# A change to a kernel

A Trainium2 kernel in raw Bass. Each change is traced through the code before it is run; then its result is given, and at the end why.

## The inputs

From the reference program:

~~~python
kernel_name = 'mk_seq_preln_d1_jaxref_r4_1837bf'
_drawn_inputs = setup_inputs
def setup_inputs(seed: int=0):
    np.random.seed(seed)
    _w = jnp.asarray
    def _L0_attn_setup():
        import jax, jax.numpy as jnp
        import numpy as np
        MAX_WAVELENGTH = 10000.0
        NEG_INF = -1000000000.0
        def apply_rope(x):
            S, D = (x.shape[1], x.shape[-1])
            inv_freq = 1.0 / MAX_WAVELENGTH ** (jnp.arange(0, D, 2, dtype=jnp.float32) / D)
            t = jnp.arange(S, dtype=jnp.float32)[:, None] * inv_freq[None, :]
            emb = jnp.concatenate([t, t], axis=-1)
            cos = jnp.cos(emb)[None, :, None, :].astype(x.dtype)
            sin = jnp.sin(emb)[None, :, None, :].astype(x.dtype)
            x1, x2 = jnp.split(x, 2, axis=-1)
            rotated = jnp.concatenate([-x2, x1], axis=-1)
            return x * cos + rotated * sin
        key = jax.random.key(seed)
        k1, k2, k3 = jax.random.split(key, 3)
        B, S, dim = (2, 512, 256)
        x = jax.random.normal(k1, (B, S, dim), dtype=jnp.float32)
        w_qkv = jax.random.normal(k2, (dim, 3 * dim), dtype=jnp.float32) * dim ** (-0.5)
        w_proj = jax.random.normal(k3, (dim, dim), dtype=jnp.float32) * dim ** (-0.5)
        b_proj = jnp.zeros((dim,), dtype=jnp.float32)
        return {'x': x, 'w_qkv': w_qkv, 'w_proj': w_proj, 'b_proj': b_proj}
    _L0_attn_in = _L0_attn_setup()
    def _L0_ffn_setup():
        import jax, jax.numpy as jnp
        import numpy as np
        INPUT_SIZE = 256
        OUTPUT_SIZE = 256
        key = jax.random.key(seed)
        kx, kt, kp, ktn, kpn = jax.random.split(key, 5)
        x = jax.random.normal(kx, (8, 512, INPUT_SIZE), dtype=jnp.float32)
        theta = jax.random.normal(kt, (INPUT_SIZE, OUTPUT_SIZE), dtype=jnp.float32) * 0.02
        phi = jax.random.normal(kp, (INPUT_SIZE, OUTPUT_SIZE), dtype=jnp.float32) * 0.02
        theta_noise = jax.random.normal(ktn, (INPUT_SIZE, OUTPUT_SIZE), dtype=jnp.float32) * 0.01
        phi_noise = jax.random.normal(kpn, (INPUT_SIZE, OUTPUT_SIZE), dtype=jnp.float32) * 0.01
        return {'x': x, 'theta': theta, 'phi': phi, 'theta_noise': theta_noise, 'phi_noise': phi_noise}
    _L0_ffn_in = _L0_ffn_setup()
    _d = {'L0_attn_x': _L0_attn_in['x'], 'L0_attn_w_qkv': _L0_attn_in['w_qkv'], 'L0_attn_w_proj': _L0_attn_in['w_proj'], 'L0_attn_b_proj': _L0_attn_in['b_proj'], 'L0_ffn_theta': _L0_ffn_in['theta'], 'L0_ffn_phi': _L0_ffn_in['phi'], 'L0_ffn_theta_noise': _L0_ffn_in['theta_noise'], 'L0_ffn_phi_noise': _L0_ffn_in['phi_noise']}
    _x0 = _d['L0_attn_x']
    _d['L0_attn_x'] = jax.random.normal(jax.random.fold_in(jax.random.key(seed), 1), (4, 2048, 256), dtype=_x0.dtype)
    del _x0
    return _d
def setup_inputs(seed=0):
    import zlib
    import numpy as np
    out = dict(_drawn_inputs(seed))
    spreads = {'L0_attn_b_proj': (0.0, 0.1)}
    factors = {'L0_ffn_theta': 8.0, 'L0_ffn_theta_noise': 8.0}
    for name, (base, spread) in spreads.items():
        noise = np.random.default_rng([zlib.crc32(name.encode()), seed]).standard_normal(out[name].shape)
        drawn = base * np.exp(spread * noise) if base else spread * noise
        out[name] = jnp.asarray(drawn.astype(out[name].dtype))
    for name, factor in factors.items():
        out[name] = (out[name] * factor).astype(out[name].dtype)
    return out
~~~

## The kernel

This version passes the check below. Parts that the changes do not touch are left out, as marked.

~~~python
from contextlib import ExitStack
import numpy as np
import concourse.bass as bass
from concourse import mybir
from concourse.alu_op_type import AluOpType as ALU
ACT = mybir.ActivationFunctionType
AX = mybir.AxisListType
F32 = mybir.dt.float32
BF16 = mybir.dt.bfloat16
P = 128
BATCH, SEQ, DIM, HEADS = 4, 2048, 256, 16
HD = DIM // HEADS
HG = 4
GROUPS = HEADS // HG
UNITS = BATCH * GROUPS
PAIRS = UNITS // 2
KT = DIM // P
SPAN = 512
SPANS = SEQ // SPAN
SUB = SPAN // P
TILES = SEQ // P
BLOCKS = BATCH * SPANS
VW = 32
VC = HD + 1
EPS = 1e-5
NEG = -1e30
Q_PARTS = (0, 0, 0, 1, 1, 2)
K_PARTS = (0, 1, 2, 0, 1, 0)
SLOTS = len(Q_PARTS)
SPLIT_ROWS = SLOTS * HD
MAX_PARTS = 3
ROWS = SPLIT_ROWS + MAX_PARTS
STEPS = [(t, j) for t in range(SPANS) for j in range(SUB * (t + 1))]
NSTEP = len(STEPS)
RING = 3
PROBS = 4
VALUES = 2
ROPE_OPS = 7
SPLIT_OPS = 5
STAT_OPS = 9
ROOT_OPS = 5
ANGLE_OPS = 10
LOADS = 2 * SLOTS * 16
def first_column(s):
    t, j = STEPS[s]
    return max(0, P * (j - SUB * t))
def width(s):
    return SPAN - first_column(s)
WORK = [sum(width(i) for i in range(s)) for s in range(NSTEP + 1)]
SPAN_AT = [WORK[STEPS.index((t, 0))] / WORK[NSTEP] for t in range(SPANS)]
def together(j):
    return max(1, SUB // (j + 1)) if j < 2 else 1
def maxima(t):
    out = []
    for j in range(SUB):
        for h in range(HG):
            out += [(SUB * t + j, h, 1, c) for c in range(t)]
            if h % together(j) == together(j) - 1:
                out.append((SUB * t + j, h + 1 - together(j), together(j), t))
    return out
def max_width(tile, c):
    return SPAN if c < tile // SUB else P * (tile % SUB + 1)
MAX_LEAD = 0.56
QK_LEAD = 0.5
X_LEAD = 0.1
V_LEAD = 0.5
SLACK = 0.2
PATIENCE = 0.1
TRIG_AT = 2.0
COARSE = ("max", "turn", "scores")
TURN_COST = 0.1
MAX_FIRST = 0.0
HOLD = 1.0
MAX_SLACK = 0.1
def finish_set(n):
    return n % 2 if n >= BLOCKS - SPANS else 0
def same_set(n):
    before = [m for m in range(n) if finish_set(m) == finish_set(n)]
    return len(before), before[-1] if before else None
def plan():
    jobs, banked = {}, {}
    def job(name, engine, took, at, after=(), lag=None):
        lag = {"PE": 0.2, "ACT": 0.13, "DVE": 0.14, "POOL": 0.17}[engine] if lag is None else lag
        jobs[name] = (engine, took, at, [a for a in after if a in jobs], lag)
    def with_bank(name, last, engine, took, at, after=()):
        banked[name] = ("out", last)
        job(("out", last), engine, took, at, [last, *after])
    order_max = before_max = before_qk = before_score = before_values = None
    def begun(at):
        u = int(at // 1)
        return ("scores", u, max(s for s in range(NSTEP) if WORK[s] <= (at - u) * WORK[NSTEP]), 0)
# ... lines 92 to 108 left out
    for at, kind, u, c in sorted(todo):
        if kind == "x":
            n = u
            unit = GROUPS * (n // SPANS)
            job(("xload", n), "SP", 0.1, at, [("xt", n - 2, 1)], 4.2)
            job(("stats", n), "DVE", 2.1, at, [("xload", n), ("apply", n - 2), begun(at - SLACK)])
            job(("dev", n), "POOL", 2.0, at, [("stats", n), ("apply", n - 1)])
            job(("apply", n), "DVE", 1.4, at, [("dev", n)])
# ... lines 117 to 119 left out
        elif kind == "qk":
# ... lines 121 to 124 left out
                job(("qk", u, c, k), "PE", 0.86, at - HOLD * k, [("out", ("xt", n, k)), before_qk, ("rope", *ago, 1), begun(at - SLACK)])
                before_qk = ("qk", u, c, k)
            with_bank(("qk", u, c, 0), ("qk", u, c, 1), "ACT", 0.5, at, [("rope", *ago, 1)])
            job(("rot", u, c), "SP", 0.3, at, [("out", ("qk", u, c, 1)), ("rope", *ago, 1)], 2.4)
            last = ((i - 1) // SPANS, (i - 1) % SPANS)
            for n in range(ROPE_OPS):
                after = [("out", ("qk", u, c, 1)), ("rope", u, c, n - 1), ("rope", *last, ROPE_OPS - 1)]
# ... lines 132 to 134 left out
                    job(("rope", u, c, n), "DVE", 0.68, at, after)
                else:
                    job(("rope", u, c, n), "POOL", 0.7 if n in (3, 5) else 1.28, at, after)
            job(("keep", u, c), "SP", 0.1, at, [("rope", u, c, ROPE_OPS - 1), ("fetch", *ago)], 2.4)
            job(("fetch", u, c), "SP", 1.0, at, [("keep", u, c), ("scores", u - 2, NSTEP - 1, 1)], 4.0)
        elif kind == "v":
            n = SPANS * (u // 2) + c
            for j in range(SUB):
                job(("v", u, c, j), "PE", 0.43, at - HOLD * (j > 0), [("out", ("xt", n, 1)), ("v", u, c, j - 1), begun(at - SLACK)])
            with_bank(("v", u, c, 0), ("v", u, c, SUB - 1), "ACT", 0.5, at)
        elif kind == "max":
# ... lines 146 to 152 left out
                with_bank(name, name, "DVE", 0.07 + wide / 970, at + step * done / total)
                before_max, done = name, done + wide
            job(("rowmax", u, c), "DVE", 0.25, at, [("out", before_max)])
            job(("split", u, c), "POOL", 1.3, at - 0.2, [("rowmax", u, c)])
            job(("turn", u, c), "PE", 0.1, at - 0.2, [("split", u, c)])
            with_bank(("turn", u, c), ("turn", u, c), "DVE", 0.2, at)
            job(("rows", u, c), "SP", 0.3, at, [("out", ("turn", u, c))], 2.4)
        elif kind == "trig":
            job(("trig",), "SP", 0.6, at, [begun(at - SLACK)], 5.0)
            for n in range(ANGLE_OPS):
                job(("angle", n), "DVE", 1.3, at, [("trig",), ("angle", n - 1)])
            for k in range(KT):
                job(("sin", k), "ACT", 2.0, at, [("angle", ANGLE_OPS - 1), ("sin", k - 1)])
        elif kind == "finish":
            n = u
            unit, t = GROUPS * (n // SPANS) + GROUPS - 1, n % SPANS
            prev = same_set(n)[1]
            free = [("qk", UNITS - 1, SPANS - 1, KT - 1), ("v", PAIRS - 1, SPANS - 1, SUB - 1)] if finish_set(n) else []
            job(("den", n), "SP", 0.1, at, [("store", unit, t), ("keepinv", prev), ("den", n - 1), begun(at - SLACK)], 2.2)
            job(("heads", n), "SP", 0.2, at, [("store", unit, t), ("wave", prev, SUB - 1), ("sin", KT - 1), ("heads", n - 1), *free], 2.5)
            job(("x3", n), "SP", 0.1, at, [("final", prev), ("x3", n - 1), begun(at - SLACK), *free], 4.2)
            job(("bias", n), "POOL", 1.3, at, [("x3", n), ("bias", n - 1)])
            job(("invert", n), "DVE", 0.5, at, [("den", n), ("invert", n - 1)])
            job(("keepinv", n), "SP", 0.1, at, [("invert", n), ("keepinv", n - 1)], 2.2)
            job(("inverse", n), "SP", 0.2, at, [("keepinv", n), ("add", prev), ("inverse", n - 1), *free], 2.5)
            job(("scale", n), "DVE", 1.25, at, [("heads", n), ("inverse", n), ("scale", n - 1)])
            for a in range(2):
                job(("proj", n, a), "PE", 8 * 4 * DIM / 2 / 2400, at + 0.1, [("scale", n), ("proj", n, a - 1), ("proj", n - 1, 1)])
# ... lines 181 to 192 left out
                    job(("power", n, j // 2), "POOL", 1.35, at + 0.2 + 0.05 * j, [("out", ("wave", n, j)), ("power", n - 1, 1)])
            job(("modulus", n), "ACT", 3.5, at + 0.4, [("power", n, 1), ("modulus", n - 1)])
            job(("add", n), "POOL", 2.5, at + 0.4, [("modulus", n), ("add", n - 1)])
            job(("final", n), "SP", 0.1, at + 0.4, [("add", n), ("final", n - 1)], 3.0)
        else:
            t = c
            for j in range(SUB * (t + 1)):
# ... lines 200 to 217 left out
                         ("out", ("v", u // 2, t, SUB - 1))])
                    before_values = ("values", u, first)
            job(("lift", u, t), "ACT", 0.6, at - 0.1, [before_values])
            job(("store", u, t), "SP", 0.1, at, [("lift", u, t)], 2.4)
    left = {name: len(j[3]) for name, j in jobs.items()}
    follow, ready_at = {}, {}
    for name, j in jobs.items():
# ... lines 225 to 228 left out
    free = dict.fromkeys(engines, 0.0)
    out = {e: [] for e in engines}
    ends, line = {}, {"ACT": [], "DVE": []}
    held, bank, prior = [None] * RING, {}, {}
    exact = None
    for name, n in left.items():
        if n == 0:
            ready_at[name] = 0.0
            ready[jobs[name][0]].append(name)
    def choice(e):
        found = []
        for name in ready[e]:
            at = ready_at[name]
            if name in banked:
                if all(o and o not in ends for o in held):
                    continue
                at = max(at, min(ends.get(o, 0.0) for o in held if not o or o in ends))
            if name[0] == "out" and line[e][0] != name:
                continue
            change = e == "PE" and exact == (name[0] in COARSE)
            found.append((max(at, free[e]) + TURN_COST * change, jobs[name][2], name))
        if not found:
            return None
        soon = min(found)[0] + PATIENCE
        return min((f for f in found if f[0] <= soon), key=lambda f: f[1])
    while any(ready.values()):
        start, _, name, e = min((*c, e) for e in engines if (c := choice(e)))
        _, took, _, _, lag = jobs[name]
        if e == "PE":
            exact = name[0] not in COARSE
        ready[e].remove(name)
        out[e].append(name)
        free[e] = start + took
# ... lines 262 to 277 left out
ORDER, BANK, PRIOR, READER, ENDS = plan()
NUMBER = {}
for _e in ("ACT", "DVE"):
    NUMBER |= {item: n for n, item in enumerate(name for name in ORDER["PE"] if READER.get(name) == _e)}
def layer_kernel(nc, x, w_qk, w_v, w_proj, b_proj, theta, phi, theta_noise, phi_noise, cosines, sines,
# ... lines 283 to 288 left out
    with ExitStack() as ctx:
        def sb(name, shape, dt=F32):
            return ctx.enter_context(nc.sbuf_tensor(name, shape, dt))
        def sem(name):
            return ctx.enter_context(nc.semaphore(name))
        banks = ctx.enter_context(nc.psum_tensor("banks", [P, 8, 512], F32))
# ... lines 295 to 298 left out
        stack_q = [sb(f"stack_q{n}", [P, SPANS, HG, SPAN], BF16) for n in range(2)]
        stack_k = [sb(f"stack_k{n}", [P, SPANS, HG, SPAN], BF16) for n in range(2)]
        v_one = [sb(f"v_one{n}", [P, TILES, 2 * HG, VC]) for n in range(2)]
        probs = sb("probs", [P, PROBS, HG, SPAN])
        wqk = sb("wqk", [P, GROUPS, KT, P])
# ... lines 304 to 306 left out
        rot = sb("rot", [P, 2, SPAN])
# ... lines 308 to 327 left out
        cos_t = sb("cos_t", [P, SEQ])
        sin_t = sb("sin_t", [P, SEQ])
        wave = sb("wave", [P, KT, 2 * DIM])
# ... lines 331 to 350 left out
        scores_pair = [banks[:, 0:2, :], banks[:, 2:4, :]]
        ring = psum[4:4 + RING]
        out_bank = psum[7]
        s_wqk = sem("query_key_weights_loaded")
        s_wv = sem("value_weights_loaded")
        s_tables = sem("rotation_tables_loaded")
        s_corner = sem("diagonal_mask_loaded")
        s_ones = sem("ones_loaded")
        s_trig_in = sem("trig_loaded")
# ... lines 360 to 386 left out
        s_fetch = [sem(f"slots_loaded{n}") for n in range(2)]
# ... lines 388 to 398 left out
        s_emptied = {"ACT": sem("bank_emptied_by_scalar"), "DVE": sem("bank_emptied_by_vector")}
        def filled(engine, item):
            engine.wait_ge(s_filled[READER[item]], NUMBER[item] + 1)
        def emptied(engine, item):
            engine.wait_ge(s_emptied[READER[item]], NUMBER[item] + 1)
        def rope(engine, ops, u, c, n):
            i = SPANS * u + c
            span = slice(c * SPAN, (c + 1) * SPAN)
            if ROPE_OPS * i + n:
                engine.wait_ge(s_rope, ROPE_OPS * i + n)
            if n == 0:
                emptied(engine, ("qk", u, c, 1))
                if i == 0:
                    engine.wait_ge(s_tables, 32)
                ins = ops.tensor_tensor(turned[:, :], raw[:, i % 2, :], cos_t[:, span], ALU.mult)
            elif n == 1:
                engine.wait_ge(s_rot[i % 2], 64 * (i // 2 + 1))
                ins = ops.tensor_tensor(crossed[:, :], rot[:, i % 2, :], sin_t[:, span], ALU.mult)
            elif n == 2:
                ins = ops.tensor_tensor(turned[:, :], turned[:, :], crossed[:, :], ALU.add)
            elif n == 3:
                if i >= 2:
                    engine.wait_ge(s_keep[i % 2], 16 * (i // 2))
                ins = ops.tensor_copy(parts[:, i % 2, 0, :], turned[:, :])
            elif n == 4:
# ... lines 424 to 429 left out
        with nc.Block() as block:
            @block.sync
            def _(sp):
                def load_block(n):
                    if n >= 2:
                        filled(sp, ("xt", n - 2, KT - 1))
                    sp.dma_start(xin[:, n % 2, :, :], x_v[n]).then_inc(s_xin[n % 2], 16)
                def swap_halves(u, c):
                    i = SPANS * u + c
                    emptied(sp, ("qk", u, c, 1))
                    if i >= 2:
                        sp.wait_ge(s_rope, ROPE_OPS * (i - 2) + 2)
                    for at in range(0, P, P // 2):
                        for own, other in ((at, at + 32), (at + 32, at)):
                            sp.dma_start(rot[own:own + 32, i % 2, :], raw[other:other + 32, i % 2, :]).then_inc(s_rot[i % 2], 16)
                def keep_parts(u, c):
                    i = SPANS * u + c
                    sp.wait_ge(s_rope, ROPE_OPS * (i + 1))
                    if i >= 2:
                        sp.wait_ge(s_fetch[i % 2], LOADS * (i // 2))
                    sp.dma_start(split[i % 2].rearrange("m r n -> r m n"), parts[:, i % 2, :, :]).then_inc(s_keep[i % 2], 16)
                def fetch_slots(u, c):
                    i = SPANS * u + c
                    sp.wait_ge(s_keep[i % 2], 16 * (i // 2 + 1))
                    if u >= 2:
                        sp.wait_ge(s_scores, 2 * NSTEP * (u - 1))
                    for side, (tile, which) in enumerate(((stack_q, Q_PARTS), (stack_k, K_PARTS))):
                        for slot, part in enumerate(which):
                            rows = split[i % 2, part, side * P // 2:(side + 1) * P // 2, :]
                            sp.dma_start(tile[u % 2][slot * HD:(slot + 1) * HD, c, :, :],
                                         rows.rearrange("(d h) n -> d h n", h=HG)).then_inc(s_fetch[i % 2], 16)
                def lay_rows(u, t):
                    i = SPANS * u + t
                    emptied(sp, ("turn", u, t))
                    if u >= 2:
                        sp.wait_ge(s_scores, 2 * NSTEP * (u - 1))
                    count = HG * SUB
                    for m in range(MAX_PARTS):
                        to = stack_q[u % 2][SPLIT_ROWS + m:SPLIT_ROWS + m + 1, t, :, :]
                        sp.dma_start(to.rearrange("m h (j n) -> m (h j) n", j=SUB),
                                     max_t[m * count:(m + 1) * count, i % 2, :]).then_inc(s_rows[i % 2], 16)
                def store_sums(u, t):
                    i = SPANS * u + t
                    sp.wait_ge(s_lift, i + 1)
                    sp.dma_start(sums_v[(u // GROUPS) * SPANS + t, u % GROUPS, :, :], o_raw[:, i % 2, :]).then_inc(s_ostore[i % 2], 16)
                def load_late():
                    for src, dst, half in ((theta, trig_a, 0), (phi, trig_a, 1), (theta_noise, trig_b, 0), (phi_noise, trig_b, 1)):
                        view = dst.rearrange("p (k s n) -> p k s n", k=KT, s=2)[:, :, half, :]
                        sp.dma_start(view, src.rearrange("(k p) n -> p k n", p=P)).then_inc(s_trig_in, 16)
                    sp.dma_start(wproj[:, :, :], w_proj.rearrange("(k p) n -> p k n", p=P)).then_inc(s_late, 16)
                    sp.dma_start(bias[:, :], b_proj.rearrange("(a n) -> a n", a=1).to_broadcast([P, DIM])).then_inc(s_late, 16)
                def sums_stored(n):
                    i = SPANS * (GROUPS * (n // SPANS) + GROUPS - 1) + n % SPANS
                    sp.wait_ge(s_ostore[i % 2], 16 * (i // 2 + 1))
                def take_late(n):
                    if finish_set(n):
                        filled(sp, ("qk", UNITS - 1, SPANS - 1, KT - 1))
                        filled(sp, ("v", PAIRS - 1, SPANS - 1, SUB - 1))
                def load_denominators(n):
                    f, (count, prev) = finish_set(n), same_set(n)
                    sums_stored(n)
                    if count:
                        sp.wait_ge(s_keepinv[f], 16 * count)
                    rows = sums_by_head[n, :, HD, :].rearrange("r (a s) -> r a s", a=P // HEADS)
                    sp.dma_start(denominators[:, f, :], rows).then_inc(s_den[f], 16)
                def keep_inverses(n):
                    f = finish_set(n)
                    sp.wait_ge(s_inverted, n + 1)
                    sp.dma_start(inverse_v[n].rearrange("r (a s) -> r a s", a=P // HEADS), denominators[:, f, :]).then_inc(s_keepinv[f], 16)
                def load_heads(n):
                    f, (count, prev) = finish_set(n), same_set(n)
                    sums_stored(n)
                    if n == 0:
                        sp.wait_ge(s_sin, KT)
                    if prev is not None:
                        filled(sp, ("wave", prev, SUB - 1))
                    take_late(n)
                    for k in range(KT):
                        heads = slice(k * HEADS // KT, (k + 1) * HEADS // KT)
                        sp.dma_start(heads_t[f][:, k, :], sums_by_head[n, heads, 0:HD, :]).then_inc(s_heads[f], 16)
                def load_inverses(n):
                    f, (count, prev) = finish_set(n), same_set(n)
                    sp.wait_ge(s_keepinv[f], 16 * (count + 1))
                    if n == 0:
                        sp.wait_ge(s_sin, KT)
                    if prev is not None:
                        sp.wait_ge(s_add, prev + 1)
                    take_late(n)
                    for k in range(KT):
                        heads = slice(k * HEADS // KT, (k + 1) * HEADS // KT)
                        rows = inverse_v[n, heads, :].unsqueeze(1).to_broadcast([HEADS // KT, HD, SPAN])
                        sp.dma_start(inverse3[f][:, k, :], rows).then_inc(s_invload[f], 16)
                def load_block3(n):
                    f, (count, prev) = finish_set(n), same_set(n)
                    if count:
                        sp.wait_ge(s_out[f], 16 * count)
                    take_late(n)
                    sp.dma_start(mid[f][:, :, :], x_v[n]).then_inc(s_x3[f], 16)
                def store_block(n):
                    f = finish_set(n)
                    sp.wait_ge(s_add, n + 1)
                    sp.dma_start(out_v[n], mid[f][:, :, :]).then_inc(s_out[f], 16)
                load_block(0)
                sp.dma_start(ident[:, :], identity).then_inc(s_ident, 16)
                sp.dma_start(wqk[:, :, :, :], w_qk.rearrange("g p k n -> p g k n")).then_inc(s_wqk, 16)
                load_block(1)
                sp.dma_start(wv[:, :, :], w_v.rearrange("(k p) n -> p k n", p=P)).then_inc(s_wv, 16)
                for name in ORDER["SP"]:
                    kind = name[0]
                    if kind == "xload" and name[1] >= 2:
                        load_block(name[1])
# ... lines 541 to 567 left out
            def _(pe):
                def bank_of(item):
                    if PRIOR[item] is not None:
                        emptied(pe, PRIOR[item])
                    return ring[BANK[item]]
                def turn_block(n, k):
                    pe.wait_ge(s_xn, n + 1)
                    bank = bank_of(("xt", n, k))
                    for j in range(SUB):
                        mm = nc.tensor.transpose(bank[:, j * P:(j + 1) * P], xin[:, n % 2, j, k * P:(k + 1) * P], ident[:, :])
                    mm.then_inc(s_filled["ACT"], 1)
                def turn_block3(n, k):
                    pe.wait_ge(s_xn3, n + 1)
                    bank = bank_of(("xt3", n, k))
                    for j in range(SUB):
                        mm = nc.tensor.transpose(bank[:, j * P:(j + 1) * P], normed3[finish_set(n)][:, j, k * P:(k + 1) * P], ident[:, :])
                    mm.then_inc(s_filled["ACT"], 1)
                def project_out(n, a):
                    pe.wait_ge(s_scaled, n + 1)
                    if n == 0:
                        pe.wait_ge(s_late, 32)
                    bank = bank_of(("proj", n, a))
                    for j in range(2):
                        at = (2 * a + j) * P
                        for k in range(KT):
                            mm = nc.tensor.matmul(bank[:, j * DIM:(j + 1) * DIM], heads_t[finish_set(n)][:, k, at:at + P], wproj[:, k, :],
                                                  start=(k == 0), stop=(k == KT - 1))
                    mm.then_inc(s_filled["DVE"], 1)
                def waves(n, j):
                    emptied(pe, ("xt3", n, KT - 1))
                    if n == 0:
                        pe.wait_ge(s_sin, KT)
                    bank = bank_of(("wave", n, j))
                    for k in range(KT):
                        mm = nc.tensor.matmul(bank, turned3[finish_set(n)][:, k, j * P:(j + 1) * P], wave[:, k, :], start=(k == 0), stop=(k == KT - 1))
                    mm.then_inc(s_filled["ACT"], 1)
                def project(u, c, k):
                    item = ("qk", u, c, 1)
                    n = SPANS * (u // GROUPS) + c
                    emptied(pe, ("xt", n, k))
                    if k == 0:
                        bank_of(item)
                    mm = nc.tensor.matmul(ring[BANK[item]], wqk[:, u % GROUPS, k, :], x_t[:, k, c * SPAN:(c + 1) * SPAN],
                                          start=(k == 0), stop=(k == KT - 1), skip_group_check=True)
                    if k == KT - 1:
                        mm.then_inc(s_filled["ACT"], 1)
                def project_values(q, c, j):
# ... lines 615 to 617 left out
                        emptied(pe, ("xt", n, 0))
                        emptied(pe, ("xt", n, 1))
                        bank_of(item)
                    at = c * SPAN + j * P
                    for k in range(KT):
                        mm = nc.tensor.matmul(ring[BANK[item]][:, j * P:(j + 1) * P], x_t[:, k, at:at + P],
                                              wv[:, k, (q % 2) * P:(q % 2 + 1) * P], start=(k == 0), stop=(k == KT - 1))
                    if j == SUB - 1:
                        mm.then_inc(s_filled["ACT"], 1)
                def maximum_scores(u, tile, h, count, c):
                    t, j = tile // SUB, tile % SUB
                    i = SPANS * u + t
                    if j == 0 and c == 0 and (h == 0 or t == 0):
                        pe.wait_ge(s_fetch[i % 2], LOADS * (i // 2 + 1))
                    bank = bank_of(("max", u, tile, h, count, c))
                    wide = max_width(tile, c)
# ... lines 634 to 640 left out
                def turn_maximum(u, t):
                    i = SPANS * u + t
                    pe.wait_ge(s_split, SPLIT_OPS * (i + 1))
                    bank = bank_of(("turn", u, t)).bitcast(BF16)
                    nc.tensor.transpose(bank[0:MAX_PARTS * HG * SUB, 0:P], max_parts[:, i % 2, :, :].rearrange("p m r -> p (m r)"),
                                        ident_bf[:, :]).then_inc(s_filled["DVE"], 1)
                def scores(u, s, pair):
                    t, j = STEPS[s]
                    g = NSTEP * u + s
                    w0 = first_column(s)
                    if j == 0 and pair == 0:
                        i = SPANS * u + t
                        pe.wait_ge(s_rows[i % 2], 16 * MAX_PARTS * (i // 2 + 1))
                    if g > 0:
                        pe.wait_ge(s_exp, 2 * (g - 1) + pair + 1)
                    for h in (2 * pair, 2 * pair + 1):
                        mm = nc.tensor.matmul(scores_bank[h][:, w0:SPAN], stack_k[u % 2][0:ROWS, j // SUB, h, (j % SUB) * P:(j % SUB + 1) * P],
                                              stack_q[u % 2][0:ROWS, t, h, w0:SPAN], start=True, stop=True)
                    mm.then_inc(s_scores, 1)
                def values(u, s):
                    t, j = STEPS[s]
                    g = NSTEP * u + s
                    w0 = first_column(s)
                    pe.wait_ge(s_exp, 2 * g + 2)
                    if j >= SUB * t:
                        pe.wait_ge(s_masked, (SUB * SPANS) * u + j + 1)
                    if j == 0:
                        if SPANS * u + t:
                            pe.wait_ge(s_lift, SPANS * u + t)
                        emptied(pe, ("v", u // 2, t, SUB - 1))
                    for h in range(HG):
                        mm = nc.tensor.matmul(out_bank[VW * h:VW * h + VC, w0:SPAN], v_one[u // 2 % 2][:, j, HG * (u % 2) + h, :],
                                              probs[:, g % PROBS, h, w0:SPAN], start=(j == 0), stop=(j == SUB * (t + 1) - 1))
                    mm.then_inc(s_av, 1)
                pe.wait_ge(s_ident, 16)
                pe.wait_ge(s_pool_setup, 5)
                pe.wait_ge(s_clear, 1)
                pe.wait_ge(s_wqk, 16)
                pe.wait_ge(s_wv, 16)
                pe.wait_ge(s_ones, 32)
                for name in ORDER["PE"]:
                    kind = name[0]
                    if kind == "xt":
# ... lines 684 to 704 left out
            def _(act):
# ... lines 706 to 732 left out
                def exps(g, pair):
                    s = g % NSTEP
                    w0 = first_column(s)
                    act.wait_ge(s_scores, 2 * g + pair + 1)
                    if g >= PROBS and pair == 0:
                        act.wait_ge(s_av, g - PROBS + 1)
                    nc.scalar.activation(probs[:, g % PROBS, 2 * pair:2 * pair + 2, w0:SPAN], scores_pair[pair][:, :, w0:SPAN],
                                         ACT.Exp).then_inc(s_exp, 1)
                def lift(u, t):
                    i = SPANS * u + t
                    act.wait_ge(s_av, NSTEP * u + STEPS.index((t, SUB * (t + 1) - 1)) + 1)
                    if i >= 2:
                        act.wait_ge(s_ostore[i % 2], 16 * (i // 2))
                    nc.scalar.activation(o_raw[:, i % 2, :], out_bank, ACT.Copy).then_inc(s_lift, 1)
                def modulus(n):
                    act.wait_ge(s_power, 2 * n + 2)
                    nc.scalar.activation(power[finish_set(n)], power[finish_set(n)], ACT.Sqrt).then_inc(s_modulus, 1)
                def table(k):
                    act.wait_ge(s_angle, ANGLE_OPS)
                    nc.scalar.activation(wave[:, k, :], trig_a.rearrange("p (k n) -> p k n", k=KT)[:, k, :], ACT.Sin).then_inc(s_sin, 1)
                act.dma_start(corner_t, corner).then_inc(s_corner, 16)
                act.dma_start(cos_t[:, :], cosines).then_inc(s_tables, 16)
                act.dma_start(sin_t[:, :], sines).then_inc(s_tables, 16)
                for n in range(2):
                    act.dma_start(stack_k[n][SPLIT_ROWS:ROWS, :, :, :].rearrange("m c h n -> m (c h n)").bitcast(F32), ones).then_inc(s_ones, 16)
                for name in ORDER["ACT"]:
                    if name[0] == "out":
# ... lines 760 to 783 left out
                def normalise(n):
                    half = n % 2
                    dve.wait_ge(s_root, ROOT_OPS * (n + 1))
                    for j in range(SUB):
                        ins = nc.vector.tensor_scalar(xin[:, half, j, :], xin[:, half, j, :], mv[:, half, j, 0:1], rstd[:, j:j + 1],
                                                      ALU.subtract, ALU.mult)
                    ins.then_inc(s_xn, 1)
                def block_stats3(n):
                    base = STAT_OPS * n
                    emptied(dve, ("proj", n, 1))
                    if n:
                        dve.wait_ge(s_xn3, n)
                    for j in range(SUB):
                        nc.vector.bn_stats(stats3[:, j, :], mid[finish_set(n)][:, j, :]).then_inc(s_stat3, 1)
                    dve.wait_ge(s_stat3, base + 4)
                    for j in range(SUB):
                        nc.vector.bn_aggr(mv3[:, j, :], stats3[:, j, :]).then_inc(s_stat3, 1)
                    dve.wait_ge(s_stat3, base + 8)
                    nc.vector.tensor_scalar(variance3[:, :], mv3[:, :, 1], EPS, None, ALU.add).then_inc(s_stat3, 1)
                def normalise3(n):
                    dve.wait_ge(s_root3, ROOT_OPS * (n + 1))
                    for j in range(SUB):
                        ins = nc.vector.tensor_scalar(normed3[finish_set(n)][:, j, :], mid[finish_set(n)][:, j, :], mv3[:, j, 0:1], rstd3[:, j:j + 1],
                                                      ALU.subtract, ALU.mult)
                    ins.then_inc(s_xn3, 1)
                def invert(n):
                    f = finish_set(n)
                    dve.wait_ge(s_den[f], 16 * (same_set(n)[0] + 1))
                    nc.vector.reciprocal(denominators[:, f, :], denominators[:, f, :]).then_inc(s_inverted, 1)
                def scale_heads(n):
                    f, (count, prev) = finish_set(n), same_set(n)
                    dve.wait_ge(s_heads[f], 16 * KT * (count + 1))
                    dve.wait_ge(s_invload[f], 16 * KT * (count + 1))
                    nc.vector.tensor_tensor(heads_t[f][:, :, :], heads_t[f][:, :, :], inverse3[f][:, :, :], ALU.mult).then_inc(s_scaled, 1)
# ... lines 818 to 825 left out
                        nc.vector.tensor_copy(max_t[:, i % 2, :], bank.bitcast(BF16)[0:MAX_PARTS * HG * SUB, 0:P]).then_inc(s_emptied["DVE"], 1)
# ... lines 827 to 831 left out
                        nc.vector.tensor_tensor(rows, bank.rearrange("p (j d) -> p j d", j=2), rows, ALU.add).then_inc(s_emptied["DVE"], 1)
# ... lines 833 to 841 left out
                def row_maximum(u, t):
                    i = SPANS * u + t
                    emptied(dve, ("max", u, SUB * t + SUB - 1, HG - 1, 1, t))
                    if i >= 2:
                        dve.wait_ge(s_split, SPLIT_OPS * (i - 2) + 1)
                    by_head = row_max[:, i % 2, :].rearrange("p (h j) -> p j h", h=HG)
                    nc.vector.tensor_reduce(by_head, chunk_max[:, i % 2, :, :, 0:t + 1], AX.X, ALU.max).then_inc(s_rowmax, 1)
# ... lines 849 to 905 left out
                def inverse_deviation(base, chain, var, guess, correction, result):
                    nc.gpsimd.tensor_tensor(guess[:, :], var, power_t[:, :], ALU.pow).then_inc(chain, 1)
                    pool.wait_ge(chain, base + 1)
                    nc.gpsimd.tensor_tensor(correction[:, :], guess[:, :], guess[:, :], ALU.mult).then_inc(chain, 1)
                    pool.wait_ge(chain, base + 2)
                    nc.gpsimd.tensor_tensor(correction[:, :], correction[:, :], var, ALU.mult).then_inc(chain, 1)
                    pool.wait_ge(chain, base + 3)
                    nc.gpsimd.tensor_scalar(correction[:, :], correction[:, :], -0.5, 1.5, ALU.mult, ALU.add).then_inc(chain, 1)
                    pool.wait_ge(chain, base + 4)
                    nc.gpsimd.tensor_tensor(result[:, :], guess[:, :], correction[:, :], ALU.mult).then_inc(chain, 1)
                def deviation(n):
                    if n == 0:
                        pool.wait_ge(s_pool_setup, 5)
                    else:
                        pool.wait_ge(s_xn, n)
                    pool.wait_ge(s_stat, STAT_OPS * (n + 1))
                    inverse_deviation(ROOT_OPS * n, s_root, variance[:, n % 2, :], guess, correction, rstd)
                def deviation3(n):
                    if n:
                        pool.wait_ge(s_xn3, n)
                    pool.wait_ge(s_stat3, STAT_OPS * (n + 1))
                    inverse_deviation(ROOT_OPS * n, s_root3, variance3[:, :], guess3, correction3, rstd3)
                def add_bias(n):
                    if n == 0:
                        pool.wait_ge(s_late, 32)
                    f = finish_set(n)
                    pool.wait_ge(s_x3[f], 16 * (same_set(n)[0] + 1))
                    nc.gpsimd.tensor_tensor(mid[f][:, :, :], mid[f][:, :, :], bias[:, :].unsqueeze(1).to_broadcast([P, SUB, DIM]),
                                            ALU.add).then_inc(s_bias, 1)
                def sum_squares(n, a):
                    emptied(pool, ("wave", n, 2 * a + 1))
                    f = finish_set(n)
                    nc.gpsimd.tensor_tensor(power[f][:, 2 * a:2 * a + 2, :], squares[f][:, :, 0:DIM], squares[f][:, :, DIM:2 * DIM],
                                            ALU.add).then_inc(s_power, 1)
                def add_modulus(n):
                    pool.wait_ge(s_modulus, n + 1)
                    f = finish_set(n)
                    nc.gpsimd.tensor_tensor(mid[f][:, :, :], mid[f][:, :, :], power[f], ALU.add).then_inc(s_add, 1)
# ... lines 944 to 958 left out
                def mask(u, s):
                    g = NSTEP * u + s
                    w0 = first_column(s)
                    pool.wait_ge(s_exp, 2 * g + 2)
                    square = probs[:, g % PROBS, :, w0:w0 + P]
                    nc.gpsimd.affine_select(out=square, in_=square, compare_op=ALU.is_ge, fill=0.0, base=0,
                                            pattern=[[0, HG], [1, P]], channel_multiplier=-1).then_inc(s_masked, 1)
# ... lines 966 to 989 left out
def tables():
    inv = (np.float32(1.0) / np.float32(10000.0) ** (np.arange(0, HD, 2, dtype=np.float32) / np.float32(HD))).astype(np.float32)
    angle = np.arange(SEQ, dtype=np.float32)[:, None] * inv[None, :]
    cos, sin = np.cos(angle).astype(np.float32), np.sin(angle).astype(np.float32)
    cos, sin = np.concatenate([cos, cos], 1), np.concatenate([-sin, sin], 1)
    scale = np.array([HD ** -0.5, 1.0], np.float32)
    def lay(t):
        t = t.T[None, :, None, :] * scale[:, None, None, None]
        return np.ascontiguousarray(np.broadcast_to(t, (2, HD, HG, SEQ)).reshape(P, SEQ).astype(np.float32))
    corner = np.where(np.arange(P)[None, :] > np.arange(P)[:, None], np.float32(NEG), np.float32(0))
    one = np.full((MAX_PARTS, SPANS * HG * SPAN // 2), 0x3F803F80, np.uint32).view(np.float32)
    return lay(cos), lay(sin), np.eye(P, dtype=np.float32), corner, one
def kernel(L0_attn_x, L0_attn_w_qkv, L0_attn_w_proj, L0_attn_b_proj, L0_ffn_theta, L0_ffn_phi,
# ... lines 1003 to 1005 left out
    cosines, sines, eye, corner, one = tables()
    w = np.asarray(L0_attn_w_qkv)
    w_qk = w[:, :2 * DIM].reshape(KT, P, 2, GROUPS, HG, HD).transpose(3, 1, 0, 2, 5, 4).reshape(GROUPS, P, KT, P)
# ... lines 1009 to 1015 left out
    args = [nc.dram_tensor(name, a.shape, F32, kind="ExternalInput").ap() for name, a in arrays.items()]
    split = nc.dram_tensor("split", [2, 3, P, SPAN], BF16, kind="Internal").ap()
    sums = nc.dram_tensor("sums", [BLOCKS * HEADS * VW, SPAN], F32, kind="Internal").ap()
    inverses = nc.dram_tensor("inverses", [BLOCKS * HEADS, SPAN], F32, kind="Internal").ap()
    out = nc.dram_tensor("out", [BATCH, SEQ, DIM], F32, kind="ExternalOutput").ap()
# ... lines 1021 to 1023 left out
~~~

## The check

Each version is built for the chip and then run in the instruction-level simulator with its race detector on. The run must end, and the outputs must be finite and agree with the reference within bounds. A version can fail by a data race, a semaphore race, a deadlock, NaN or inf, wrong values, a read of memory that it has not written, or a refusal by the build. The simulator fills memory that was never written with NaN and refuses most reads of bytes that still belong to an earlier tile. The race detector takes semaphore waits and drains, with what follows from them, as order. Queue order serves between TensorE's matmuls and transposes, except in the row-tile case below; on another engine it does not order a compute instruction's write after an earlier compute instruction's read, whatever the distance. It also counts as data races, when nothing orders them, two engines on one PSUM bank and 32-partition quadrant, reads included; two matmuls from different row tiles of one tiling mode into one bank and quadrant; and two Pool instructions in which different Q7 cores both read or both write the same 16 partitions, the cores being counted from each operand's start partition. A wait on an engine's compute instruction covers its earlier compute instructions. Most reads of SBUF or PSUM bytes last written under another tensor's name are refused, padding included.

## Change 1, to the kernel above

~~~diff
--- before.py
+++ after.py
@@ -26,6 +26,7 @@
 NEG = -1e30
 Q_PARTS = (0, 0, 0, 1, 1, 2)
 K_PARTS = (0, 1, 2, 0, 1, 0)
+SLOT_RUNS = ((0, 0, 0, 3, True), (0, 3, 1, 2, True), (0, 5, 2, 1, True), (1, 0, 0, 3, False), (1, 3, 0, 2, False), (1, 5, 0, 1, True))
 SLOTS = len(Q_PARTS)
 SPLIT_ROWS = SLOTS * HD
 MAX_PARTS = 3
@@ -34,13 +35,13 @@
 NSTEP = len(STEPS)
 RING = 3
 PROBS = 4
-VALUES = 2
+VALUES = 1
 ROPE_OPS = 7
 SPLIT_OPS = 5
 STAT_OPS = 9
 ROOT_OPS = 5
 ANGLE_OPS = 10
-LOADS = 2 * SLOTS * 16
+LOADS = len(SLOT_RUNS) * 16
 def first_column(s):
     t, j = STEPS[s]
     return max(0, P * (j - SUB * t))
@@ -64,13 +65,16 @@
 QK_LEAD = 0.5
 X_LEAD = 0.1
 V_LEAD = 0.5
-SLACK = 0.2
+SLACK = 0.4
 PATIENCE = 0.1
 TRIG_AT = 2.0
 COARSE = ("max", "turn", "scores")
 TURN_COST = 0.1
 MAX_FIRST = 0.0
 HOLD = 1.0
+STICK = 0.05
+RUN = 4.0
+TURN_LAG = 1.0
 MAX_SLACK = 0.1
 def finish_set(n):
     return n % 2 if n >= BLOCKS - SPANS else 0
@@ -110,7 +114,7 @@
         if kind == "x":
             n = u
             unit = GROUPS * (n // SPANS)
-            job(("xload", n), "SP", 0.1, at, [("xt", n - 2, 1)], 4.2)
+            job(("xload", n), "SP", 0.45, at, [("xt", n - 2, 1)], (4.8, 8.0)[n] if n < 2 else 4.2)
             job(("stats", n), "DVE", 2.1, at, [("xload", n), ("apply", n - 2), begun(at - SLACK)])
             job(("dev", n), "POOL", 2.0, at, [("stats", n), ("apply", n - 1)])
             job(("apply", n), "DVE", 1.4, at, [("dev", n)])
@@ -125,7 +129,7 @@
                 job(("qk", u, c, k), "PE", 0.86, at - HOLD * k, [("out", ("xt", n, k)), before_qk, ("rope", *ago, 1), begun(at - SLACK)])
                 before_qk = ("qk", u, c, k)
             with_bank(("qk", u, c, 0), ("qk", u, c, 1), "ACT", 0.5, at, [("rope", *ago, 1)])
-            job(("rot", u, c), "SP", 0.3, at, [("out", ("qk", u, c, 1)), ("rope", *ago, 1)], 2.4)
+            job(("rot", u, c), "SP", 2.4, at, [("out", ("qk", u, c, 1)), ("rope", *ago, 1)], 1.8)
             last = ((i - 1) // SPANS, (i - 1) % SPANS)
             for n in range(ROPE_OPS):
                 after = [("out", ("qk", u, c, 1)), ("rope", u, c, n - 1), ("rope", *last, ROPE_OPS - 1)]
@@ -135,8 +139,8 @@
                     job(("rope", u, c, n), "DVE", 0.68, at, after)
                 else:
                     job(("rope", u, c, n), "POOL", 0.7 if n in (3, 5) else 1.28, at, after)
-            job(("keep", u, c), "SP", 0.1, at, [("rope", u, c, ROPE_OPS - 1), ("fetch", *ago)], 2.4)
-            job(("fetch", u, c), "SP", 1.0, at, [("keep", u, c), ("scores", u - 2, NSTEP - 1, 1)], 4.0)
+            job(("keep", u, c), "SP", 0.45, at, [("rope", u, c, ROPE_OPS - 1), ("fetch", *ago)], 2.4)
+            job(("fetch", u, c), "SP", 2.7, at, [("keep", u, c), ("scores", u - 2, NSTEP - 1, 1)], 2.2)
         elif kind == "v":
             n = SPANS * (u // 2) + c
             for j in range(SUB):
@@ -153,12 +157,12 @@
                 with_bank(name, name, "DVE", 0.07 + wide / 970, at + step * done / total)
                 before_max, done = name, done + wide
             job(("rowmax", u, c), "DVE", 0.25, at, [("out", before_max)])
-            job(("split", u, c), "POOL", 1.3, at - 0.2, [("rowmax", u, c)])
+            job(("split", u, c), "POOL", 1.3, at - 0.2, [("rowmax", u, c)], TURN_LAG)
             job(("turn", u, c), "PE", 0.1, at - 0.2, [("split", u, c)])
             with_bank(("turn", u, c), ("turn", u, c), "DVE", 0.2, at)
-            job(("rows", u, c), "SP", 0.3, at, [("out", ("turn", u, c))], 2.4)
+            job(("rows", u, c), "SP", 1.7, at, [("out", ("turn", u, c))], 1.8)
         elif kind == "trig":
-            job(("trig",), "SP", 0.6, at, [begun(at - SLACK)], 5.0)
+            job(("trig",), "SP", 2.6, at, [begun(at - SLACK)], 5.0)
             for n in range(ANGLE_OPS):
                 job(("angle", n), "DVE", 1.3, at, [("trig",), ("angle", n - 1)])
             for k in range(KT):
@@ -168,13 +172,13 @@
             unit, t = GROUPS * (n // SPANS) + GROUPS - 1, n % SPANS
             prev = same_set(n)[1]
             free = [("qk", UNITS - 1, SPANS - 1, KT - 1), ("v", PAIRS - 1, SPANS - 1, SUB - 1)] if finish_set(n) else []
-            job(("den", n), "SP", 0.1, at, [("store", unit, t), ("keepinv", prev), ("den", n - 1), begun(at - SLACK)], 2.2)
-            job(("heads", n), "SP", 0.2, at, [("store", unit, t), ("wave", prev, SUB - 1), ("sin", KT - 1), ("heads", n - 1), *free], 2.5)
-            job(("x3", n), "SP", 0.1, at, [("final", prev), ("x3", n - 1), begun(at - SLACK), *free], 4.2)
+            job(("den", n), "SP", 0.5, at, [("store", unit, t), ("keepinv", prev), ("den", n - 1), begun(at - SLACK)], 2.2)
+            job(("heads", n), "SP", 1.1, at, [("store", unit, t), ("wave", prev, SUB - 1), ("sin", KT - 1), ("heads", n - 1), *free], 2.5)
+            job(("x3", n), "SP", 0.45, at, [("final", prev), ("x3", n - 1), begun(at - SLACK), *free], 4.2)
             job(("bias", n), "POOL", 1.3, at, [("x3", n), ("bias", n - 1)])
             job(("invert", n), "DVE", 0.5, at, [("den", n), ("invert", n - 1)])
-            job(("keepinv", n), "SP", 0.1, at, [("invert", n), ("keepinv", n - 1)], 2.2)
-            job(("inverse", n), "SP", 0.2, at, [("keepinv", n), ("add", prev), ("inverse", n - 1), *free], 2.5)
+            job(("keepinv", n), "SP", 0.35, at, [("invert", n), ("keepinv", n - 1)], 2.2)
+            job(("inverse", n), "SP", 1.1, at, [("keepinv", n), ("add", prev), ("inverse", n - 1), *free], 4.5)
             job(("scale", n), "DVE", 1.25, at, [("heads", n), ("inverse", n), ("scale", n - 1)])
             for a in range(2):
                 job(("proj", n, a), "PE", 8 * 4 * DIM / 2 / 2400, at + 0.1, [("scale", n), ("proj", n, a - 1), ("proj", n - 1, 1)])
@@ -193,7 +197,7 @@
                     job(("power", n, j // 2), "POOL", 1.35, at + 0.2 + 0.05 * j, [("out", ("wave", n, j)), ("power", n - 1, 1)])
             job(("modulus", n), "ACT", 3.5, at + 0.4, [("power", n, 1), ("modulus", n - 1)])
             job(("add", n), "POOL", 2.5, at + 0.4, [("modulus", n), ("add", n - 1)])
-            job(("final", n), "SP", 0.1, at + 0.4, [("add", n), ("final", n - 1)], 3.0)
+            job(("final", n), "SP", 0.4, at + 0.4, [("add", n), ("final", n - 1)], 3.0)
         else:
             t = c
             for j in range(SUB * (t + 1)):
@@ -218,7 +222,7 @@
                          ("out", ("v", u // 2, t, SUB - 1))])
                     before_values = ("values", u, first)
             job(("lift", u, t), "ACT", 0.6, at - 0.1, [before_values])
-            job(("store", u, t), "SP", 0.1, at, [("lift", u, t)], 2.4)
+            job(("store", u, t), "SP", 0.35, at, [("lift", u, t)], 2.4)
     left = {name: len(j[3]) for name, j in jobs.items()}
     follow, ready_at = {}, {}
     for name, j in jobs.items():
@@ -230,7 +234,7 @@
     out = {e: [] for e in engines}
     ends, line = {}, {"ACT": [], "DVE": []}
     held, bank, prior = [None] * RING, {}, {}
-    exact = None
+    exact, since = None, 0.0
     for name, n in left.items():
         if n == 0:
             ready_at[name] = 0.0
@@ -246,7 +250,8 @@
             if name[0] == "out" and line[e][0] != name:
                 continue
             change = e == "PE" and exact == (name[0] in COARSE)
-            found.append((max(at, free[e]) + TURN_COST * change, jobs[name][2], name))
+            stick = STICK * change if free[e] - since < RUN else 0.0
+            found.append((max(at, free[e]) + TURN_COST * change, jobs[name][2] + stick, name))
         if not found:
             return None
         soon = min(found)[0] + PATIENCE
@@ -255,6 +260,8 @@
         start, _, name, e = min((*c, e) for e in engines if (c := choice(e)))
         _, took, _, _, lag = jobs[name]
         if e == "PE":
+            if exact != (name[0] not in COARSE):
+                since = start
             exact = name[0] not in COARSE
         ready[e].remove(name)
         out[e].append(name)
@@ -408,8 +415,8 @@
                 engine.wait_ge(s_rope, ROPE_OPS * i + n)
             if n == 0:
                 emptied(engine, ("qk", u, c, 1))
-                if i == 0:
-                    engine.wait_ge(s_tables, 32)
+                if i < 2:
+                    engine.wait_ge(s_tables, 32 * (i + 1))
                 ins = ops.tensor_tensor(turned[:, :], raw[:, i % 2, :], cos_t[:, span], ALU.mult)
             elif n == 1:
                 engine.wait_ge(s_rot[i % 2], 64 * (i // 2 + 1))
@@ -453,11 +460,12 @@
                     sp.wait_ge(s_keep[i % 2], 16 * (i // 2 + 1))
                     if u >= 2:
                         sp.wait_ge(s_scores, 2 * NSTEP * (u - 1))
-                    for side, (tile, which) in enumerate(((stack_q, Q_PARTS), (stack_k, K_PARTS))):
-                        for slot, part in enumerate(which):
-                            rows = split[i % 2, part, side * P // 2:(side + 1) * P // 2, :]
-                            sp.dma_start(tile[u % 2][slot * HD:(slot + 1) * HD, c, :, :],
-                                         rows.rearrange("(d h) n -> d h n", h=HG)).then_inc(s_fetch[i % 2], 16)
+                    for side, slot, part, count, same in SLOT_RUNS:
+                        rows = split[i % 2, part:part + (1 if same else count), side * P // 2:(side + 1) * P // 2, :]
+                        if same:
+                            rows = rows.to_broadcast([count, P // 2, SPAN])
+                        tile = (stack_q, stack_k)[side][u % 2][slot * HD:(slot + count) * HD, c, :, :]
+                        sp.dma_start(tile.rearrange("p h n -> p (h n)"), rows.rearrange("m (d h) n -> m d (h n)", h=HG)).then_inc(s_fetch[i % 2], 16)
                 def lay_rows(u, t):
                     i = SPANS * u + t
                     emptied(sp, ("turn", u, t))
@@ -531,9 +539,10 @@
                     sp.dma_start(out_v[n], mid[f][:, :, :]).then_inc(s_out[f], 16)
                 load_block(0)
                 sp.dma_start(ident[:, :], identity).then_inc(s_ident, 16)
-                sp.dma_start(wqk[:, :, :, :], w_qk.rearrange("g p k n -> p g k n")).then_inc(s_wqk, 16)
+                sp.dma_start(wqk[:, 0, :, :], w_qk[0]).then_inc(s_wqk, 16)
                 load_block(1)
                 sp.dma_start(wv[:, :, :], w_v.rearrange("(k p) n -> p k n", p=P)).then_inc(s_wv, 16)
+                sp.dma_start(wqk[:, 1:GROUPS, :, :], w_qk[1:GROUPS].rearrange("g p k n -> p g k n")).then_inc(s_wqk, 16)
                 for name in ORDER["SP"]:
                     kind = name[0]
                     if kind == "xload" and name[1] >= 2:
@@ -607,6 +616,8 @@
                     emptied(pe, ("xt", n, k))
                     if k == 0:
                         bank_of(item)
+                        if u < 2 and c == 0:
+                            pe.wait_ge(s_wqk, 16 * (u + 1))
                     mm = nc.tensor.matmul(ring[BANK[item]], wqk[:, u % GROUPS, k, :], x_t[:, k, c * SPAN:(c + 1) * SPAN],
                                           start=(k == 0), stop=(k == KT - 1), skip_group_check=True)
                     if k == KT - 1:
@@ -618,6 +629,8 @@
                         emptied(pe, ("xt", n, 0))
                         emptied(pe, ("xt", n, 1))
                         bank_of(item)
+                        if q == 0 and c == 0:
+                            pe.wait_ge(s_wv, 16)
                     at = c * SPAN + j * P
                     for k in range(KT):
                         mm = nc.tensor.matmul(ring[BANK[item]][:, j * P:(j + 1) * P], x_t[:, k, at:at + P],
@@ -650,6 +663,8 @@
                     w0 = first_column(s)
                     if j == 0 and pair == 0:
                         i = SPANS * u + t
+                        if i == 0:
+                            pe.wait_ge(s_ones, 32)
                         pe.wait_ge(s_rows[i % 2], 16 * MAX_PARTS * (i // 2 + 1))
                     if g > 0:
                         pe.wait_ge(s_exp, 2 * (g - 1) + pair + 1)
@@ -675,9 +690,6 @@
                 pe.wait_ge(s_ident, 16)
                 pe.wait_ge(s_pool_setup, 5)
                 pe.wait_ge(s_clear, 1)
-                pe.wait_ge(s_wqk, 16)
-                pe.wait_ge(s_wv, 16)
-                pe.wait_ge(s_ones, 32)
                 for name in ORDER["PE"]:
                     kind = name[0]
                     if kind == "xt":
@@ -751,8 +763,9 @@
                     act.wait_ge(s_angle, ANGLE_OPS)
                     nc.scalar.activation(wave[:, k, :], trig_a.rearrange("p (k n) -> p k n", k=KT)[:, k, :], ACT.Sin).then_inc(s_sin, 1)
                 act.dma_start(corner_t, corner).then_inc(s_corner, 16)
-                act.dma_start(cos_t[:, :], cosines).then_inc(s_tables, 16)
-                act.dma_start(sin_t[:, :], sines).then_inc(s_tables, 16)
+                for columns in (slice(0, SPAN), slice(SPAN, SEQ)):
+                    act.dma_start(cos_t[:, columns], cosines[:, columns]).then_inc(s_tables, 16)
+                    act.dma_start(sin_t[:, columns], sines[:, columns]).then_inc(s_tables, 16)
                 for n in range(2):
                     act.dma_start(stack_k[n][SPLIT_ROWS:ROWS, :, :, :].rearrange("m c h n -> m (c h n)").bitcast(F32), ones).then_inc(s_ones, 16)
                 for name in ORDER["ACT"]:
~~~

### Trace

1. The hunks in the diff's order.
- `SLOT_RUNS` is new: six tuples of side, slot, part, count, same.
- `VALUES` goes from 2 to 1. `LOADS` goes from 2*6*16 = 192 to 6*16 = 96.
- `SLACK`, `STICK`, `RUN`, `TURN_LAG`, the durations in `plan()` and the `since` variable alter the order of jobs and the ring banks.
- `rope`: the wait on `s_tables` is 32 at i = 0 and 64 at i = 1.
- `fetch_slots`: six DMAs replace twelve, from `split` to `stack_q`/`stack_k`.
- SP preamble: `wqk[:, 0]` and `wqk[:, 1:4]` are loaded by two DMAs, both on `s_wqk`.
- PE: the waits on `s_wqk`, `s_wv` and `s_ones` leave the preamble and go into `project`, `project_values` and `scores`.
- ACT preamble: `cos_t` and `sin_t` are each loaded in two column pieces, four DMAs on `s_tables`.

2. Do the slot runs reproduce the old layout? `Q_PARTS` is (0,0,0,1,1,2). The side-0 runs give slots 0-2 part 0, slots 3-4 part 1 and slot 5 part 2. `K_PARTS` is (0,1,2,0,1,0). The side-1 runs give slots 0,1,2 parts 0,1,2, slots 3,4 parts 0,1 and slot 5 part 0. All twelve slots match.

3. Are the addresses of the new fetch right? For the run (1, 0, 0, 3, False) the source is `split[i % 2, 0:3, 64:128, :]`, shape [3, 64, 512], viewed as [3, 16, 2048]. Row 4d+h at column n lands at (d, 512h+n). The destination is partitions 0-47 of `stack_k[u % 2][..., c, :, :]`, flattened to [48, 2048], with contiguous h and n. Partition 16m+d receives part m, dimension d, which is what the old `"(d h) n -> d h n"` gave. Only the source has several outer dims, and it is in DRAM, so no SBUF dim beyond the first steps partitions. The `same` runs repeat a source, which the Trainium skill's DMA page permits. Source and destination differ in rank (3 against 2) with equal element counts. The unchanged `lay_rows` also pairs a [1, 16, 128] view with [16, 128], though there the extra dim has size 1, so this stays a small residual build risk.

4. Counts of `s_fetch`: six DMAs of 16 make 96 = `LOADS` per visit. `keep_parts` waits for `LOADS * (i // 2)`: 0 trips at i < 2, 96 at i = 2, 31*96 at i = 63. `maximum_scores` waits for `LOADS * (i // 2 + 1)`. Before visit i issues, `keep_parts(i)` has seen the whole count of visit i-2 of that parity, so no two visits share the semaphore in flight. The full count is met only by all six.

5. Weight coverage. `project` waits 16 at u = 0, c = 0 and 32 at u = 1, c = 0. The chain `before_qk` keeps the `qk` jobs in one order, so groups 1 to 3 are read only after 32, which both DMAs must complete. That wait is sound. `s_wv` has a single DMA and its wait of 16 is full.

6. Is the wait of 16 at u = 0 sound? SP issues:
`sp.dma_start(wqk[:, 0, :, :], w_qk[0]).then_inc(s_wqk, 16)`
`load_block(1)`
`sp.dma_start(wv[:, :, :], ...)`
`sp.dma_start(wqk[:, 1:GROUPS, :, :], ...).then_inc(s_wqk, 16)`
No `wait_ge` stands between the two `s_wqk` DMAs: `load_block(1)` skips its wait because n < 2. Both can be in flight together. Each raises `s_wqk` by 16 in sixteen pieces, one for each SDMA engine. The value 16 can be, for example, 12 pieces of the first and 4 of the second. The Trainium skill's page on DMA bandwidth and descriptors says that when two DMAs in flight share one semaphore, early engine completions of the later one can fill the count before the earlier has landed, and that completion is not FIFO per issuing engine. The queue they share therefore supplies no order. Unless the PE already knows that the first has landed, `pe.wait_ge(s_wqk, 16)` can be met by different increments.

7. Could another PE wait close that? Before the first `project` the PE waits for `s_ident`, `s_pool_setup`, `s_clear` and the emptying of `("xt", 0, k)`. These follow `load_block(0)` and the identity load, among others, and neither of these two is the first `wqk` load. Waiting for an earlier SP DMA says nothing of a later one. Nothing holds the second `s_wqk` DMA back until the PE has passed 16. The question stays open.

8. The same question for the tables. ACT issues cos[0:512], sin[0:512], cos[512:2048], sin[512:2048], each +16 on `s_tables`, with no wait between. `rope` at i = 0 waits for 32. The final total is 64, so pieces of the third and fourth DMA can make up a missing piece of the first two. It is the same pattern at a second place. The wait of 64 at i = 1 is a full total and covers all columns. The engine of step n = 1 at i = 0 waits for `s_rope` of n = 0, and inherits the unsound wait of 32.

9. How did the old code stand? `s_wqk` had one DMA and a wait of 16; `s_tables` had two DMAs and a wait of 32. Each wait asked for the full sum. `s_late` 32, `s_ones` 32 and `s_rot` 64 per visit also ask for full sums, while `s_xin`, `s_keep` and `s_fetch` are split by parity. The partial-sum waits are new with this change.

10. `s_ones`: two DMAs, first awaited at `scores` with i = 0, at the full 32. The operand rows of `maximum_scores` are left out, so whether it reads rows 96-98 of `stack_k` earlier is not settled here. `project_values` gates on q = 0, c = 0; its guard is partly left out.

11. The plan: order and banks both derive from the same simulated run, and `PRIOR`, `NUMBER` and `READER` follow from it. `stick` alters only the priority key, not readiness. `VALUES` is used in lines left out. No cycle is visible: `keep` depends on `fetch` of two visits ago and `rot` on `rope`, as the emitted waits do.

12. Weighing: the partial-count wait in step 8 holds as a fault on every schedule, since its DMAs are issued at the start without a wait between them. A detector that asks which increments can satisfy a wait should object at `s_wqk` 16 or at `s_tables` 32. The read of weights or tables still in flight would be the accompanying data race, but the primary defect is the semaphore count. The expected result is a semaphore race, met early in the run.

Verdict before the run: it fails with a semaphore race (chance of passing: 7 in 100).

### Result

The version failed with a semaphore race.

~~~text
SemaphoreRace: DVE (I-21011) waits for semaphore $102 rotation_tables_loaded >= 32, which can be met by Activation (I-16972) (incremented it to 16), Activation (I-16973) (incremented it to 32) and also by Activation (I-16974) (incremented it to 48), Activation (I-16975) (incremented it to 64): on hardware the wait may pass after either.
~~~

## Trying a fix

Step 8 found this fault. The DVE wait for `rotation_tables_loaded` >= 32 is `rope`'s at i = 0; I-16972 to I-16975 are the four table DMAs in issue order. Step 6 names the same pattern at `s_wqk`. Each later group needs its own semaphore.

~~~diff
--- before.py
+++ after.py
@@ -360,6 +360,8 @@
         out_bank = psum[7]
         s_wqk = sem("query_key_weights_loaded")
+        s_wqk_rest = sem("query_key_weights_rest_loaded")
         s_wv = sem("value_weights_loaded")
         s_tables = sem("rotation_tables_loaded")
+        s_tables_rest = sem("rotation_tables_rest_loaded")
         s_corner = sem("diagonal_mask_loaded")
         s_ones = sem("ones_loaded")
@@ -417,5 +419,5 @@
                 emptied(engine, ("qk", u, c, 1))
                 if i < 2:
-                    engine.wait_ge(s_tables, 32 * (i + 1))
+                    engine.wait_ge((s_tables, s_tables_rest)[i], 32)
                 ins = ops.tensor_tensor(turned[:, :], raw[:, i % 2, :], cos_t[:, span], ALU.mult)
             elif n == 1:
@@ -543,5 +545,5 @@
                 load_block(1)
                 sp.dma_start(wv[:, :, :], w_v.rearrange("(k p) n -> p k n", p=P)).then_inc(s_wv, 16)
-                sp.dma_start(wqk[:, 1:GROUPS, :, :], w_qk[1:GROUPS].rearrange("g p k n -> p g k n")).then_inc(s_wqk, 16)
+                sp.dma_start(wqk[:, 1:GROUPS, :, :], w_qk[1:GROUPS].rearrange("g p k n -> p g k n")).then_inc(s_wqk_rest, 16)
                 for name in ORDER["SP"]:
                     kind = name[0]
@@ -618,5 +620,5 @@
                         bank_of(item)
                         if u < 2 and c == 0:
-                            pe.wait_ge(s_wqk, 16 * (u + 1))
+                            pe.wait_ge((s_wqk, s_wqk_rest)[u], 16)
                     mm = nc.tensor.matmul(ring[BANK[item]], wqk[:, u % GROUPS, k, :], x_t[:, k, c * SPAN:(c + 1) * SPAN],
                                           start=(k == 0), stop=(k == KT - 1), skip_group_check=True)
@@ -764,7 +766,7 @@
                     nc.scalar.activation(wave[:, k, :], trig_a.rearrange("p (k n) -> p k n", k=KT)[:, k, :], ACT.Sin).then_inc(s_sin, 1)
                 act.dma_start(corner_t, corner).then_inc(s_corner, 16)
-                for columns in (slice(0, SPAN), slice(SPAN, SEQ)):
-                    act.dma_start(cos_t[:, columns], cosines[:, columns]).then_inc(s_tables, 16)
-                    act.dma_start(sin_t[:, columns], sines[:, columns]).then_inc(s_tables, 16)
+                for columns, loaded in ((slice(0, SPAN), s_tables), (slice(SPAN, SEQ), s_tables_rest)):
+                    act.dma_start(cos_t[:, columns], cosines[:, columns]).then_inc(loaded, 16)
+                    act.dma_start(sin_t[:, columns], sines[:, columns]).then_inc(loaded, 16)
                 for n in range(2):
                     act.dma_start(stack_k[n][SPLIT_ROWS:ROWS, :, :, :].rearrange("m c h n -> m (c h n)").bitcast(F32), ones).then_inc(s_ones, 16)
~~~

Each of the four semaphores now gets exactly what its one wait asks: 32 for each half of the tables, 16 for each part of `wqk`. Later visits inherit the order through `s_rope` and the PE's own waits. Two more semaphores are taken, which should fit. What remains open is a second fault behind this one, in the new plan order, in `VALUES` or in a left-out reader that relied on the old PE preamble waits. Chance of passing: 82 in 100.

The patched version passed the check.

The run confirms that the five hunks together pass; it was not run on a chip. The patch cures the fault: each wait asks for the full sum of its own semaphore. It keeps the split loads, the early starts and the new plan, at the price of two more semaphores. No version was run with only the tables split, so the `s_wqk` hunks are not proven by a run of their own.

## Why change 1 failed

The rule, from the message, is that no wait may be satisfiable by different increments. The Trainium skill's page on DMA bandwidth and descriptors gives the ground: a completion arrives as up to sixteen separate increments, and DMAs on one queue need not complete in order.

Before the change each wait asked for everything that its semaphore would ever receive, 32 on `s_tables` and 16 on `s_wqk`. A chip could be harmed: `cos_t` or `sin_t` could be read before its first columns land (not run).

The trace in hindsight. Step 8 holds, and decided it for the semaphore in the message. Step 6 found the same pattern at `s_wqk`, 16 of 32, which the patched version also splits; no run shows it reported.

The recounts hold: six DMAs of 16 give 96, visit 63 waits for 31*96, and rows 96 to 98 follow from 6*16 and 3. Step 3's doubt about the shapes is settled for the build, since the patched version keeps those fetches. Steps 10 and 11 rested partly on left-out lines, and said so for the operand rows, the guard and `VALUES`; the patched version keeps the moved waits and the new plan, and passes.

To carry over. When one load is split into several DMAs on the same semaphore so that a consumer can start early, and no wait stands between them, check that each wait asks for their full sum. Without a wait between the DMAs, a partial sum by itself identifies no particular DMA, even on one queue.
